# A change to a kernel

A Trainium2 kernel in Tile. Each change is traced through the code before it is run; then its result is given, and at the end why.

## The inputs

The reference program's inputs, by name, type and shape:

~~~text
L0_attn_x: float32 [4, 512, 128]
L0_attn_w_down_q: float32 [64, 128]
L0_attn_w_down_kv: float32 [64, 128]
L0_attn_w_up_q: float32 [1024, 64]
L0_attn_w_up_k: float32 [1024, 64]
L0_attn_w_up_v: float32 [1024, 64]
L0_attn_w_out: float32 [128, 1024]
L0_attn_ln_scale: float32 [128]
L0_attn_ln_bias: float32 [128]
L0_ffn_gate_w: float32 [8, 128]
L0_ffn_gate_b: float32 [8]
L0_ffn_w1: float32 [8, 128, 512]
L0_ffn_b1: float32 [8, 512]
L0_ffn_w3: float32 [8, 128, 512]
L0_ffn_b3: float32 [8, 512]
L0_ffn_w2: float32 [8, 256, 128]
L0_ffn_b2: float32 [8, 128]
L0_ffn_sw1: float32 [128, 512]
L0_ffn_sb1: float32 [512]
L0_ffn_sw3: float32 [128, 512]
L0_ffn_sb3: float32 [512]
L0_ffn_sw2: float32 [256, 128]
L0_ffn_sb2: float32 [128]
L1_attn_Wq: float32 [128, 128]
L1_attn_bq: float32 [128]
L1_attn_Wk: float32 [128, 128]
L1_attn_bk: float32 [128]
L1_attn_Wv: float32 [128, 128]
L1_attn_bv: float32 [128]
L1_attn_Wo: float32 [128, 128]
L1_attn_bo: float32 [128]
L1_attn_beta: float32 [16]
L1_ffn_router_w: float32 [8, 128]
L1_ffn_lora_down: float32 [8, 16, 128]
L1_ffn_lora_up: float32 [8, 128, 16]
L2_attn_W_q: float32 [128, 128]
L2_attn_b_q: float32 [128]
L2_attn_W_k: float32 [128, 128]
L2_attn_b_k: float32 [128]
L2_attn_W_v: float32 [128, 128]
L2_attn_b_v: float32 [128]
L2_attn_W_o: float32 [128, 128]
L2_attn_b_o: float32 [128]
L2_ffn_Wg: float32 [128, 8]
L2_ffn_W1: float32 [8, 128, 512]
L2_ffn_W2: float32 [8, 512, 128]
L3_attn_Wq: float32 [128, 128]
L3_attn_bq: float32 [128]
L3_attn_Wk: float32 [128, 128]
L3_attn_bk: float32 [128]
L3_attn_Wv: float32 [128, 128]
L3_attn_bv: float32 [128]
L3_attn_Wo: float32 [128, 128]
L3_attn_bo: float32 [128]
L3_ffn_W_r: float32 [128, 128]
L3_ffn_W_k: float32 [128, 128]
L3_ffn_W_v: float32 [128, 128]
L3_ffn_mu_r: float32 [128]
L3_ffn_mu_k: float32 [128]
~~~

## The kernel

This version passes the check below. Parts that the changes do not touch are left out, as marked.

~~~python
import math
from contextlib import ExitStack
from types import SimpleNamespace
import numpy as np
import concourse.bass as bass
import concourse.tile as tile
from concourse import mybir
from concourse._compat import with_exitstack
F32 = mybir.dt.float32
AF = mybir.ActivationFunctionType
ALU = mybir.AluOpType
AX = mybir.AxisListType
PSUM = bass.MemoryType.PSUM
P = 128
B, S, D = 4, 512, 128
NT = S // P
EPS = 1e-5
NE = 8
# ... lines 19 to 24 left out
CAP = S // NE
HID = 512
ROOM = B * S + P
def done(b):
    return (b + 1) * 2 * S // P + NE - 1
NTL = done(B - 1)
NEG = -1.0e30
WHOLE = 1.5 * 2.0**23
def shape_constants():
# ... lines 34 to 42 left out
    c["iota"] = np.broadcast_to(np.arange(NE * CAP), (P, NE * CAP))
    c["slot0"] = np.broadcast_to(CAP * np.arange(NE), (P, NE))
    c["slot01"] = np.broadcast_to((2 * CAP * np.arange(NE)[None] + CAP * np.arange(2)[:, None]).ravel(), (P, 2 * NE))
# ... lines 46 to 50 left out
    c["first"] = np.broadcast_to(NE - e, (P, NE))
# ... lines 52 to 93 left out
def laid_out(i):
# ... lines 95 to 98 left out
    w13 = [both(k).reshape(n, D, L0_I, 2).transpose(1, 0, 3, 2) for k in ("w1", "w3")]
# ... lines 100 to 105 left out
    a["w2"] = both("w2").reshape(n, 2, P, D).transpose(2, 0, 1, 3)
# ... lines 107 to 118 left out
        up.append(np.stack([w.T, swapped.T], axis=1))
# ... lines 120 to 167 left out
def tile_macaron(ctx: ExitStack, tc: tile.TileContext, a: dict, out: bass.AP):
# ... lines 169 to 174 left out
    nc.vector.tensor_reduce(top, worst, AX.X, ALU.max)
# ... lines 176 to 179 left out
    bad = look.tile([1, 1], mybir.dt.int32, tag="bad", name="bad")
# ... lines 181 to 188 left out
def program(ctx: ExitStack, tc: tile.TileContext, a: dict, out: bass.AP, worst):
# ... lines 190 to 205 left out
    def load(pool, key, shape=None, rows=None, later=None):
        src = a[key]
        shape = list(src.shape) if shape is None else shape
        t = pool.tile(shape, F32, tag="w_" + key, name="w_" + key)
# ... lines 210 to 262 left out
    def ranks(v, n):
# ... lines 264 to 272 left out
        nc.vector.tensor_reduce(rank, gt, AX.X, ALU.add)
# ... lines 274 to 281 left out
    def exps(logits, n):
        mx = tiny.tile([P, n], F32, tag="mx", name="mx")
        nc.vector.tensor_reduce(mx, logits, AX.X, ALU.max)
# ... lines 285 to 288 left out
    def to_shares(ex, n):
        sm = tiny.tile([P, n], F32, tag="sm", name="sm")
        nc.vector.tensor_reduce(sm, ex, AX.X, ALU.add)
# ... lines 292 to 301 left out
    def expert(w, work, b, e, xnT, comb):
# ... lines 303 to 309 left out
                t1 = work.tile([P, S], F32, tag="t1", name="t1", bufs=3)
# ... lines 311 to 322 left out
        for t in range(NT):
            for c in range(2):
                nc.tensor.matmul(po[:, t * P : (t + 1) * P], lhsT=h[:, c, t * P : (t + 1) * P], rhs=w["w2"][:, e, c, :], start=(c == 0), stop=(c == 1))
# ... lines 326 to 349 left out
    def by_expert(w, rooms, key):
        sorted_x, sorted_y = rooms
        I32 = mybir.dt.int32
# ... lines 353 to 356 left out
        rows = kept([P, B, 2, NT], "rows")
# ... lines 358 to 365 left out
        sent = []
        group = f"rows{key}"
        def apart(k):
            k = k.ins
            if sent:
                tc.declare_no_dep(k, group=group, reason="rows of their own")
            tc.add_to_no_dep_group(group, k)
            sent.append(k)
        def route(b, work, rows_pool=None, slow=False):
# ... lines 375 to 413 left out
            at = work.tile([P, NT, NE], F32, tag="at", name="at")
# ... lines 415 to 418 left out
            nc.vector.tensor_reduce(rows[:, b], mine, AX.X, ALU.add)
# ... lines 420 to 422 left out
            def weigh():
# ... lines 424 to 427 left out
                nc.vector.tensor_reduce(share[:, b], part, AX.X, ALU.add)
# ... lines 429 to 458 left out
        def common(b, work):
# ... lines 460 to 466 left out
                    t1 = work.tile([P, S], F32, tag="t1", name="t1", bufs=3)
# ... lines 468 to 481 left out
            for t in range(NT):
                for c in range(2):
                    nc.tensor.matmul(po[:, t * P : (t + 1) * P], lhsT=h[:, c, t * P : (t + 1) * P], rhs=w["w2"][:, NE, c, :], start=(c == 0), stop=(c == 1))
# ... lines 485 to 495 left out
        def plan(work):
# ... lines 497 to 501 left out
            for e in range(NE):
                r = nc.values_load(ibase[0:1, e : e + 1], engines=(ENG.SP,), min_val=0, max_val=ROOM * NE - P, skip_runtime_bounds_check_because="an expert's end")
# ... lines 504 to 515 left out
            first = work.tile([P, B, NE], F32, tag="first", name="first")
            nc.vector.tensor_reduce(first, low, AX.X, ALU.add)
            ahead = work.tile([P, B], F32, tag="ahead", name="ahead")
            nc.vector.tensor_reduce(ahead, made[:, :B, :], AX.X, ALU.add)
            nc.vector.tensor_tensor(first, first, ahead.unsqueeze(2).to_broadcast([P, B, NE]), ALU.add)
            lead = work.tile([P, B * NE], F32, tag="lead", name="lead")
            by = lead.rearrange("p (b e) -> p b e", b=B)
            nc.vector.tensor_tensor(by, made[:, :B, :], first, ALU.subtract)
            nc.vector.scalar_tensor_tensor(by, by, float(P), w["c_room"].unsqueeze(1).to_broadcast([P, B, NE]), ALU.mult, ALU.add)
            nc.vector.tensor_tensor(run, first, run, ALU.add)
# ... lines 526 to 534 left out
            nc.vector.tensor_reduce(who, steps, AX.X, ALU.add)
# ... lines 536 to 545 left out
            def places():
# ... lines 547 to 555 left out
                for b in range(B):
                    at = []
                    for k, table in enumerate((start, own, other)):
# ... lines 559 to 561 left out
                        nc.vector.tensor_reduce(v, mine, AX.X, ALU.add)
# ... lines 563 to 571 left out
        def tiles(work, iwho, later=()):
# ... lines 573 to 575 left out
            def fetch(u):
                xs = work.tile([P, 2, D], F32, tag="xs", name="xs", bufs=5)
                for k, i in enumerate(units[u]):
                    r = nc.values_load(iwho[0:1, 1, i : i + 1], engines=(ENG.SP,), min_val=0, max_val=ROOM * NE - P, skip_runtime_bounds_check_because="a tile's row")
                    got = nc.sync.dma_start(out=xs[:, k, :], in_=sorted_x[bass.ds(r, P), :]).ins
                    for s in sent:
# ... lines 582 to 604 left out
                nc.vector.tensor_tensor(v[:, :n], pa[:, :n, :], st[u]["t1"][:, :n], ALU.mult)
# ... lines 606 to 614 left out
            def down(u, part):
# ... lines 616 to 626 left out
                for k in range(n):
                    for c in range(2):
                        nc.tensor.matmul(py[:, k * P : (k + 1) * P], lhsT=st[u]["hT"][:, (2 * k + c) * P : (2 * k + c + 1) * P], rhs=w["w2"][:, bass.ds(st[u]["e"][k], 1), c].rearrange("p o d -> p (o d)"), start=(c == 0), stop=(c == 1))
                y = work.tile([P, 2, D], F32, tag="ys", name="ys", bufs=3)
# ... lines 631 to 661 left out
        def back(b, work, late=3):
# ... lines 663 to 666 left out
            for t in range(NT):
                for j in range(2):
                    y = work.tile([P, D], F32, tag="yg", name="yg", bufs=5)
                    nc.gpsimd.indirect_dma_start(out=y, out_offset=None, in_=sorted_y[: done(b) * P, :], in_offset=bass.IndirectOffsetOnAxis(ap=ito[:, b, j, t : t + 1], axis=0), bounds_check=done(b) * P - 1, oob_is_err=False)
                    got.append((t, j, y))
                    if len(got) > late:
# ... lines 673 to 678 left out
    def chain(*parts):
        for p in parts:
            yield from p
# ... lines 682 to 693 left out
    def l0_attn(w, work):
# ... lines 695 to 697 left out
        NP = L0_H // 2
# ... lines 699 to 702 left out
        def begin(b):
# ... lines 704 to 720 left out
            U = work.tile([P, NP, S], F32, tag="U", name="U")
# ... lines 722 to 725 left out
        def prepare(hp, cT):
# ... lines 727 to 737 left out
            for n, _ in heads_of(hp):
                nm = tiny.tile([P, NT], F32, tag="nm", name="nm", bufs=2)
                for t2 in range(NT // 2):
# ... lines 741 to 744 left out
                    nc.vector.tensor_reduce(nm[:, 2 * t2 : 2 * t2 + 2], sc, AX.X, ALU.max, negate=True)
# ... lines 746 to 754 left out
        late = []
        def attend(hp, V, U, sums):
            for n, h in heads_of(hp):
# ... lines 758 to 765 left out
                if late:
                    late.pop()()
# ... lines 768 to 777 left out
                late.append(values)
        def end(b, U, sums):
            late.pop()()
# ... lines 781 to 791 left out
        made = {0: begin(0)}
        in_turns(prepare(0, made[0][0]))
        for n, (b, hp) in enumerate(todo):
            ahead = []
            if n + 1 < len(todo):
                b1, hp1 = todo[n + 1]
                if hp1 == 0:
                    made[b1] = begin(b1)
                ahead = [prepare(hp1, made[b1][0])]
            in_turns(attend(hp, *made[b][1:]), *ahead)
            if hp == NP - 1:
                end(b, *made[b][2:])
# ... lines 804 to 853 left out
    def l0_attn_quick(w, work, head, made, first, early, late):
# ... lines 855 to 857 left out
        NP = L0_H // 2
# ... lines 859 to 875 left out
        def end(b, U, sums):
# ... lines 877 to 904 left out
        raw, qk = first
        ends, begins, side = [], [], iter(())
# ... lines 907 to 915 left out
        for n, (b, hp) in enumerate(todo):
# ... lines 917 to 922 left out
            for half in range(2):
                pTs.append(work.tile([P, 2, 2, S], F32, tag="pT", name="pT", bufs=3))
                for t in (2 * half, 2 * half + 1):
                    if t == NT - 1 and n + 1 < len(todo):
                        if n + 2 < len(todo):
                            b1, hp1 = todo[n + 2]
                            if hp1 == 0:
                                finish(chain(*begins))
# ... lines 931 to 933 left out
            if advance(ends):
                side = late(b - 1)
# ... lines 936 to 944 left out
            if advance(ends):
                side = late(b - 1)
            else:
                aside(2)
            if hp == NP - 1:
                finish(side)
                ends.append(end(b, U, sums))
# ... lines 952 to 957 left out
        finish(chain(*ends))
        return late(B - 1)
    deep = [4]
    def normed_parts(b, work, got, engine=nc.vector, bufs=None):
# ... lines 962 to 979 left out
    def lora(b, w, work):
# ... lines 981 to 994 left out
        gate = tiny.tile([P, 1], F32, tag="gate1", name="gate1", bufs=4)
        nc.vector.tensor_reduce(gate, ex[:, 0, :], AX.X, ALU.add)
# ... lines 997 to 1000 left out
        nc.scalar.activation(dT, pd, AF.Identity, scale=gate)
# ... lines 1002 to 1017 left out
    held = []
    def l1_attn(s, w, work, qkv):
# ... lines 1020 to 1038 left out
        else:
# ... lines 1040 to 1042 left out
            def add_up(m):
                nc.vector.tensor_reduce(scf[:, :, m], prs[m].rearrange("p t (h d) -> p (t h) d", d=DH), AX.X, ALU.add)
# ... lines 1045 to 1053 left out
            nc.vector.tensor_reduce(mx, scf, AX.X, ALU.max)
# ... lines 1055 to 1061 left out
            nc.vector.tensor_reduce(sm, scf, AX.X, ALU.add)
# ... lines 1063 to 1083 left out
    def l1_row(b, w, work, qkv):
        return chain(lora(b, w, work), l1_attn(b, w, work, qkv), lora(b, w, work))
    def padded_attn(n, w, work, causal):
# ... lines 1087 to 1097 left out
        def begin(b):
# ... lines 1099 to 1112 left out
        def prepare(g, xnT, got):
# ... lines 1114 to 1121 left out
            for t in range(NT):
# ... lines 1123 to 1130 left out
                for j2 in range(NJ // 2):
                    nc.vector.tensor_reduce(nm[:, t, 2 * j2 : 2 * j2 + 2, DH], sc[j2][:, :, :cols], AX.X, ALU.max, negate=True)
# ... lines 1133 to 1139 left out
        late = []
        def attend(b, g, U, qa, kT):
            pTs = [work.tile([P, 2, NT, S], F32, tag="pT", name="pT", bufs=2) for _ in range(NJ // 2)]
            for t in range(NT):
# ... lines 1144 to 1154 left out
                if t == 0 and late:
                    late.pop()()
# ... lines 1157 to 1164 left out
            late.append(values)
        def end(b, U):
            late.pop()()
# ... lines 1168 to 1182 left out
        made, ready = {0: begin(0)}, []
        in_turns(prepare(0, made[0][0], ready))
        for n, (b, g) in enumerate(todo):
            ahead, got = [], []
            if n + 1 < len(todo):
                b1, g1 = todo[n + 1]
                if g1 == 0:
                    made[b1] = begin(b1)
                ahead = [prepare(g1, made[b1][0], got)]
            in_turns(attend(b, g, made[b][1], *ready), *ahead)
            if g == NG - 1:
                end(b, made[b][1])
            ready = got
    def heads_at_once(rows, w, work, tasks, w3, late):
# ... lines 1197 to 1206 left out
        def begin(k):
# ... lines 1208 to 1268 left out
        def end(k):
# ... lines 1270 to 1282 left out
        def end_all(k):
# ... lines 1284 to 1288 left out
            xn = late().tile([P, NT, D], F32, tag="xns", name="xns", bufs=2)
            xnT = keep.tile([P, S], F32, tag=f"xnT{b}", name=f"xnT{b}")
            mixed = [late().tile([P, S], F32, tag=f"t{m}", name=f"t{m}") for m in range(2)]
            kT = late().tile([P, S], F32, tag="kT3", name="kT3")
# ... lines 1293 to 1322 left out
            for i in range(2):
                lo = max(cols[i].start, 1)
                for m in (1, 0):
                    t0 = mixed[m]
                    nc.vector.tensor_scalar(t0[:, lo : cols[i].stop], xnT[:, lo - 1 : cols[i].stop - 1], w3["nmu"][:, m : m + 1], None, ALU.mult)
                    nc.vector.scalar_tensor_tensor(t0[:, cols[i]], xnT[:, cols[i]], w3["l3_mu"][:, m : m + 1], t0[:, cols[i]], ALU.mult, ALU.add)
            xr, xk = mixed
            halves = []
            rr = late().tile([P, S], F32, tag="r3", name="r3")
            for i in range(2):
                pkr = big()
                nc.tensor.matmul(pkr[:, 0, :N], lhsT=w3["l3_wk"], rhs=xk[:, cols[i]], start=True, stop=True)
                for j, t in enumerate(tiles[i]):
                    nc.tensor.matmul(pkr[:, 1, j * P : (j + 1) * P], lhsT=xr[:, t * P : (t + 1) * P], rhs=w3["l3_wr"], start=True, stop=True)
# ... lines 1337 to 1342 left out
            for i in range(2):
                pv = spare()
                for j, t in enumerate(tiles[i]):
                    nc.tensor.matmul(pv[:, j * P : (j + 1) * P], lhsT=kT[:, t * P : (t + 1) * P], rhs=w3["l3_wv"], start=True, stop=True)
# ... lines 1347 to 1363 left out
        def add_stream(name, unit, after=(), ready=0.0, first=False):
            s = SimpleNamespace(name=name, unit=unit, after=set(after), ready=ready)
            streams.insert(0 if first else len(streams), s)
        def through_with(name, ready):
            for o in streams:
                if name in o.after:
                    o.after.discard(name)
# ... lines 1371 to 1383 left out
        def side(room):
            while room > 0:
                s = next((s for s in streams if not s.after and s.ready <= now[0]), None)
# ... lines 1387 to 1389 left out
        for name, unit, after in tasks:
            if name.startswith("begin"):
                k = int(name[5:])
                unit = begin(k)
                after = list(after) + ([f"end{k - 2}"] if k > 1 else []) + ([f"begin{k - 1}"] if k else [])
            add_stream(name, unit, after)
            if name.startswith("begin") and k < len(rows) - 1:
                add_stream(f"end{k}", end(k), [f"turn{k}.{NG - 1}"])
        todo = [(k, *s) for k in range(len(rows)) for s in steps_of(k)]
        pTs, waiting, po = {}, [], []
        i = 0
        def values():
            n = waiting.pop(0)
            k, g, parts, ends = todo[n]
# ... lines 1404 to 1407 left out
            if ends:
                U = work.tile([P, S], F32, tag="U", name="U", bufs=3)
# ... lines 1410 to 1414 left out
        while i < len(todo) or waiting or streams:
            going = i < len(todo) and todo[i][0] in made
            if going:
                busy[0] = True
                k, g, parts, ends = todo[i]
# ... lines 1420 to 1433 left out
            elif not going:
                busy[0] = False
                able = [s for s in streams if not s.after]
                s = next((s for s in able if s.ready <= now[0]), None)
                if s is None:
                    s = min(able, key=lambda s: s.ready)
# ... lines 1440 to 1449 left out
    def l2_gates(sh, m, n, gt):
        pick = tiny.tile([P, n, NE], F32, tag="pick", name="pick", bufs=1)
        nc.vector.scalar_tensor_tensor(pick, sh, 0.5, m, ALU.mult, ALU.mult)
        nc.vector.tensor_reduce(gt, pick, AX.X, ALU.add)
# ... lines 1454 to 1461 left out
        nc.tensor.matmul(before, lhsT=w["c_before"], rhs=m, start=True, stop=False)
        nc.tensor.matmul(before[:, 1:, :], lhsT=w["c_ones"], rhs=sofar, start=False, stop=True)
    def l2_slots(before, m, n, first, none):
        pos = tiny.tile([P, n, NE], F32, tag="pos", name="pos", bufs=1)
        nc.vector.tensor_tensor(pos, before, m, ALU.mult)
        place = tiny.tile([P, n], F32, tag="place", name="place", bufs=2)
        nc.vector.tensor_reduce(place, pos, AX.X, ALU.add)
        slot = tiny.tile([P, n], F32, tag="slot", name="slot", bufs=2)
        k = first.shape[1]
        split = lambda v: v.rearrange("p (i t) e -> p i t e", i=k)
        at = tiny.tile([P, n, NE], F32, tag="at2", name="at2", bufs=1)
        nc.vector.tensor_tensor(split(at), split(m), first.unsqueeze(2).to_broadcast([P, k, n // k, NE]), ALU.mult)
        nc.vector.tensor_reduce(slot, at, AX.X, ALU.add)
        nc.vector.tensor_tensor(slot, slot, place, ALU.add)
        nc.vector.tensor_scalar(place, place, float(CAP), float(none), ALU.is_ge, ALU.mult)
        nc.vector.tensor_tensor(slot, slot, place, ALU.add)
        return slot
    def l2_ffn(w, work, rows):
        routes, rest = l2_parts(w, work, rows)
        return chain(together(*routes) if len(rows) == 2 else chain(*routes), rest)
    def l2_parts(w, work, rows):
        NP = NE // 2
        NH = HID // P
        nr = len(rows)
        Xe = work.tile([P, NE, nr, CAP], F32, tag="Xe", name="Xe")
        gates = [work.tile([P, NT], F32, tag=f"gate{i}", name=f"gate{i}") for i in range(nr)]
        sent = [work.tile([P, NP, S], F32, tag=f"sent{i}", name=f"sent{i}") for i in range(nr)]
        def route(i, b):
            got = []
            yield from normed_parts(b, work, got, nc.scalar, 2)
            xn, xnT = got
            lg = tiny.tile([P, NT, NE], F32, tag="lg", name="lg", bufs=2)
            l2_shares(xnT, w, lg)
            sh = exps(lg, NT)
            yield
            to_shares(sh, NT)
            m = chosen(sh, NT, 1)
            l2_gates(sh, m, NT, gates[i])
            pp = one()
            before = pp[:, : NT * NE].rearrange("p (t e) -> p t e", t=NT)
            l2_counts(before, m, l2_sofar(m, 1)[:, 0], w)
            slot = l2_slots(before, m, NT, w["c_slot0"].unsqueeze(1), 2 * NE * CAP)
            px = one()
            ds = []
            for t in range(NT):
                d = work.tile([P, NE * CAP], F32, tag="disp", name="disp", bufs=8)
                nc.vector.tensor_scalar(d, w["c_iota"], slot[:, t : t + 1], None, ALU.is_equal)
                nc.tensor.matmul(px, lhsT=xn[:, t, :], rhs=d, start=(t == 0), stop=(t == NT - 1))
                ds.append(d)
            nc.scalar.copy(Xe[:, :, i, :], px.rearrange("p (e c) -> p e c", e=NE))
            for q in range(NP):
                pt = one()
                for t in range(NT):
                    nc.tensor.transpose(pt[:, t * P : (t + 1) * P], ds[t][:, q * P : (q + 1) * P], ident)
                nc.scalar.copy(sent[i][:, q, :], pt)
                yield
        def rest():
            EO = work.tile([P, NP, nr, D], F32, tag="EO", name="EO")
            per = 512 // (nr * CAP)
            for q in range(NP):
                hs = []
                for e in (2 * q, 2 * q + 1):
                    h = work.tile([P, NH, nr, CAP], F32, tag="h2", name="h2", bufs=3)
                    for c0 in range(0, NH, per):
                        ph = one()
                        for m in range(per):
                            c = c0 + m
                            nc.tensor.matmul(ph[:, m * nr * CAP : (m + 1) * nr * CAP], lhsT=w["l2_w1"][:, e, c * P : (c + 1) * P], rhs=Xe[:, e].rearrange("p b c -> p (b c)"), start=True, stop=True)
                        nc.scalar.activation(h[:, c0 : c0 + per].rearrange("p m b c -> p (m b c)"), ph, AF.Gelu_apprx_tanh)
                    hs.append(h)
                    yield
                po = one()
                for m in range(2):
                    for i in range(nr):
                        for c in range(NH):
                            nc.tensor.matmul(po[64 * m : 64 * m + 64, i * D : (i + 1) * D], lhsT=hs[m][:, c, i, :], rhs=w["l2_w2"][:, 2 * q + m, c, :], start=(c == 0), stop=(c == NH - 1))
                nc.vector.tensor_copy(EO[:, q].rearrange("p b d -> p (b d)"), po[:, : nr * D])
                yield
            for i, b in enumerate(rows):
                po = one()
                for t in range(NT):
                    for q in range(NP):
                        nc.tensor.matmul(po[:, t * P : (t + 1) * P], lhsT=sent[i][:, q, t * P : (t + 1) * P], rhs=EO[:, q, i, :], start=(q == 0), stop=(q == NP - 1))
                for t in range(NT):
# ... lines 1546 to 1555 stand in the diff
        nr = len(rows)
        n = nr * NT
        none = nr * NE * CAP
        tag = lambda s: f"{s}_{nr}"
        lg = work.tile([P, n, NE], F32, tag=tag("lg"), name="lg2")
        gates.append(work.tile([P, n], F32, tag=tag("gate"), name="gate2", bufs=2))
        islot.append(work.tile([P, n], mybir.dt.int32, tag=tag("islot"), name="islot", bufs=2))
        gates, islot = gates[0], islot[0]
        xns = [keep.tile([P, NT, D], F32, tag="xn", name="xns", bufs=3) if nr == 1 else work.tile([P, NT, D], F32, tag=tag("xns"), name="xns", bufs=2) for _ in range(nr)]
        for b, xn in zip(rows, xns):
            finish(layernorm_parts(x[b], xn))
            yield 0.0, 5.0, 3.7
        xnTs = []
        for b, xn in zip(rows, xns):
            xnT = keep.tile([P, S], F32, tag=f"xnT{b}", name=f"xnT{b}")
            nc.scalar.copy(xnT, transposed(xn))
            xnTs.append(xnT)
            yield 0.5, 0.9, 0.0
        for i in range(nr):
            l2_shares(xnTs[i], w, lg[:, i * NT : (i + 1) * NT, :])
            if i < nr - 1:
                yield 0.9, 0.0, 0.2
        sh = to_shares(exps(lg, n), n)
        best = tiny.tile([P, n], F32, tag="best", name="best", bufs=1)
        nc.vector.tensor_reduce(best, sh, AX.X, ALU.max)
        nc.vector.tensor_scalar(gates, best, 0.5, None, ALU.mult)
        order = tiny.tile([P, n, NE], F32, tag="order", name="order", bufs=1)
        nc.vector.tensor_tensor(order, sh, wide(best, n), ALU.is_equal)
        nc.vector.tensor_tensor(order, order, w["c_first"].unsqueeze(1).to_broadcast([P, n, NE]), ALU.mult)
        nc.vector.tensor_reduce(best, order, AX.X, ALU.max)
        m = work.tile([P, n, NE], F32, tag=tag("chosen"), name="chosen2")
        nc.vector.tensor_tensor(m, order, wide(best, n), ALU.is_equal)
        sofar = l2_sofar(m, nr)
        yield 0.9, 5.0, 3.0
        pp = one()
        before = pp[:, : n * NE].rearrange("p (t e) -> p t e", t=n)
        for i in range(nr):
            r = slice(i * NT, (i + 1) * NT)
            l2_counts(before[:, r, :], m[:, r, :], sofar[:, i], w)
        first = w["c_slot01"].rearrange("p (i e) -> p i e", i=2) if nr == 2 else w["c_slot0"].unsqueeze(1)
        slot = l2_slots(before, m, n, first, 4 * none)
        nc.vector.tensor_tensor(slot, slot, w["c_spare"] if nr == 2 else w["c_spare0"], ALU.min)
        nc.vector.tensor_copy(islot, slot)
        yield 0.9, 2.5, 1.6
        for i in range(nr):
            for t in range(NT):
                k = nc.gpsimd.indirect_dma_start(out=xs[:, :], out_offset=bass.IndirectOffsetOnAxis(ap=islot[:, i * NT + t : i * NT + t + 1], axis=0), in_=xns[i][:, t, :], in_offset=None, bounds_check=2 * none - 1, oob_is_err=False).ins
                if sent:
                    tc.declare_no_dep(k, group=key, reason="slots of their own")
                tc.add_to_no_dep_group(key, k)
# ... lines 1606 to 1612 stand in the diff
        nr = len(rows)
# ... lines 1614 to 1626 stand in the diff
            for j in range(4):
                nc.tensor.transpose(pt[:, j * P : (j + 1) * P], X[:, 4 * q + j, :], ident)
            nc.vector.tensor_copy(flat[:, 512 * q : 512 * q + 512], pt)
# ... lines 1630 to 1636 stand in the diff
                ph = spare().rearrange("p (j c m) -> p j c m", j=2, c=NH)
            for j in range(2):
                for c in range(NH):
                    nc.tensor.matmul(ph[:, j, c, :], lhsT=w["l2_w1"][:, 2 * q + j, c * P : (c + 1) * P], rhs=XT[:, 2 * q + j, :], start=True, stop=True)
            nc.vector.tensor_copy(h, ph)
            hs.append(h)
            yield 1.8, 0.0 if q < NE // 2 - 1 else 2.0, 0.6 * nr
        for h in hs:
            nc.scalar.activation(h, h, AF.Gelu_apprx_tanh)
        yield 0.0, 2.5 + 2.0 * nr, 0.0
        if nr == 2:
            for q in range(2):
                y = work.tile([P, 4, D], F32, tag=tag("y"), name="y", bufs=2)
                for j2 in range(2):
                    py = spare()
                    for j in range(2):
                        e = 4 * q + 2 * j2 + j
                        for c in range(NH):
                            nc.tensor.matmul(py[:, j * D : (j + 1) * D], lhsT=hs[e // 2][:, e % 2, c, :], rhs=w["l2_w2"][:, e, c, :], start=(c == 0), stop=(c == NH - 1))
                    nc.vector.tensor_copy(y[:, 2 * j2 : 2 * j2 + 2, :], py[:, : 2 * D].rearrange("p (e d) -> p e d", e=2))
                    if j2:
# ... lines 1658 to 1664 stand in the diff
                    for c in range(NH):
                        for j in range(2):
                            nc.tensor.matmul(py[64 * j : 64 * j + 64, q * D : (q + 1) * D], lhsT=hs[2 * q2 + q][:, j, c, :], rhs=w["l2_w2"][:, 4 * q2 + 2 * q + j, c, :], start=(c == 0), stop=(c == NH - 1), tile_position=(0, 64 * j))
                nc.vector.tensor_copy(y[:, 2 * q2 : 2 * q2 + 2, :], py[:, : 2 * D].rearrange("p (q d) -> p q d", q=2))
# ... lines 1669 to 1674 stand in the diff
            v = x[rows[i]][:, t, :]
# ... lines 1676 to 1682 stand in the diff
                    add()
                yield 0.0, 1.1, 0.3
        while late:
            add()
        yield 0.0, 2.0, 0.7
    def l3_others(w, pool):
        nmu = pool.tile([P, 2], F32, tag="nmu", name="nmu")
        nc.vector.tensor_scalar(nmu, w["l3_mu"], -1.0, 1.0, ALU.mult, ALU.add)
        w["nmu"] = nmu
    def l3_ffn(b, w, get, last):
        work = get()
        mu, nmu = w["l3_mu"], w["nmu"]
        xn = work.tile([P, NT, D], F32, tag="xns", name="xns", bufs=2)
        finish(layernorm_parts(x[b], xn))
        yield 0.0, 5.0, 3.7
        xnT = keep.tile([P, S], F32, tag=f"xnT{b}", name=f"xnT{b}")
        nc.scalar.copy(xnT, transposed(xn))
        mixed = []
        for m in (1, 0):
            t0 = work.tile([P, S], F32, tag=f"t{m}", name=f"t{m}")
            nc.vector.memset(t0[:, 0:1], 0.0)
            nc.vector.tensor_scalar(t0[:, 1:], xnT[:, : S - 1], nmu[:, m : m + 1], None, ALU.mult)
            nc.vector.scalar_tensor_tensor(t0, xnT, mu[:, m : m + 1], t0, ALU.mult, ALU.add)
            mixed.append(t0)
        xk, xr = mixed
        yield 0.5, 3.2, 2.3
        pk = spare()
        nc.tensor.matmul(pk, lhsT=w["l3_wk"], rhs=xk, start=True, stop=True)
        kT = work.tile([P, S], F32, tag="kT3", name="kT3")
        nc.scalar.activation(kT, pk, AF.Relu)
        nc.vector.tensor_tensor(kT, kT, kT, ALU.mult)
        yield 0.9, 1.1, 0.3
        pr = spare()
        for t in range(NT):
            nc.tensor.matmul(pr[:, t * P : (t + 1) * P], lhsT=xr[:, t * P : (t + 1) * P], rhs=w["l3_wr"], start=True, stop=True)
        r = work.tile([P, S], F32, tag="r3", name="r3")
        nc.scalar.activation(r, pr, AF.Tanh, scale=0.5)
        yield 0.9, 1.1, 0.3
        pv = spare()
        for t in range(NT):
            nc.tensor.matmul(pv[:, t * P : (t + 1) * P], lhsT=kT[:, t * P : (t + 1) * P], rhs=w["l3_wv"], start=True, stop=True)
        nc.vector.scalar_tensor_tensor(r, r, 1.0, pv, ALU.add, ALU.mult)
        nc.vector.scalar_tensor_tensor(x[b], quads(r), 0.25, x[b], ALU.mult, ALU.add)
        if last:
            nc.sync.dma_start(out=out[b * S : (b + 1) * S, :].rearrange("(t p) d -> p t d", p=P), in_=x[b])
        yield 0.9, 1.8, 1.4
    def loads(pool, keys, bcast=(), later=None):
        w = {k: load(pool, k, later=later) for k in keys}
        for k in bcast:
            w[k] = load(pool, k, [P, a[k].shape[1]], rows=P, later=later)
        return w
    def l1_weights(pool):
        w1 = loads(pool, ["router_w", "lora_down", "lora_up", "c_own", "l1_wqkv", "l1_wo"], ["l1_bqkv", "l1_bo", "l1_beta"])
        l1_scaled(w1, pool)
        return w1
    def sub(f, w, *args):
        with tc.tile_pool(name="work", bufs=1, reuse_waits="tile") as work:
            f(w, work, *args)
    attn_keys = ["w_down", "w_up_qk", "w_out", "ln_scale", "ln_bias", "c_rope"]
    with tc.tile_pool(name="w0", bufs=1, reuse_waits="tile") as wp:
        if worst is None:
            w0 = loads(wp, ["gate_w", "w13", "b1", "b3", "w2", "b2", "c_ones"] + attn_keys, ["gate_b"])
            wv = wp.tile([P, L0_H * L0_DH], F32, tag="w_up_v", name="w_up_v")
            nc.sync.dma_start(out=wv[64:128, :], in_=a["w_up_v"])
            nc.sync.dma_start(out=wv[:L0_H, :], in_=a["c_pair"])
            w0["w_up_v"] = w0["c_pair"] = wv
            sub(l0_ffn, w0)
            sub(l0_attn, w0)
            sub(l0_ffn, w0)
        else:
            w0 = loads(wp, ["gate_w", "c_before", "c_ones", "c_room"], ["gate_b"])
            behind, later = [], []
            head = tc.alloc_tile_pool(name="attn", bufs=1, reuse_waits="tile")
            w0.update(loads(head, [k for k in attn_keys if k != "w_up_qk"] + ["c_pick0", "c_spread0"], later=behind))
            w0["w_up_qk"] = head.tile([P, L0_H * L0_DH], F32, tag="w_up_qk", name="w_up_qk")
            behind.append((w0["w_up_qk"], a["w_up_qk"][:, 0, :]))
            w0.update(loads(wp, ["w13", "bs", "w2", "b2_wide"], later=later))
            later += behind
            dram = ctx.enter_context(tc.tile_pool(name="rooms", bufs=1, space=bass.MemoryType.DRAM))
            rooms = [dram.tile([r, D], F32, tag=t, name=t) for t, r in (("sorted_x", ROOM * NE), ("sorted_y", NTL * P))]
            pair_rooms = [[dram.tile([4 * S, D], F32, tag=t, name=t) for t in (f"pair_x{i}", f"pair_y{i}")] for i in range(2)]
            row_rooms = [[dram.tile([2 * S, D], F32, tag=t, name=t) for t in (f"row_x{b}", f"row_y{b}")] for b in range(B)]
            with tc.tile_pool(name="work", bufs=1, reuse_waits="tile") as work:
# ... lines 1766 to 1773 left out
                mix = by_expert(w0, rooms, 1)
                routes = [mix.route(b, wp, work if b == B - 1 else None) for b in range(B)]
                shared = [mix.common(b, work) for b in range(B)]
                fold = mix.fold()
                rest = chain(fold, *shared)
# ... lines 1779 to 1784 left out
                finish(chain(*routes))
                iwho, places = mix.plan(work)
# ... lines 1787 to 1796 left out
                first, second = chain(places, mix.back(0, wp), l0_begin(0, w0, head, made, 1), projected()), mix.back(1, wp)
                for _ in mix.tiles(work, iwho, later[3:]):
                    if not mix.ready(0):
                        step(places)
                    elif next(first, first) is first and mix.ready(1):
                        step(second)
                values_to_outputs(w0, pairs)
                finish(chain(first, second))
                zeros = work.tile([P, D], F32, tag="zeros", name="zeros")
                nc.gpsimd.memset(zeros, 0.0)
                for px, py in pair_rooms:
                    for e in range(NE):
                        nc.sync.dma_start(out=px[e * P : (e + 1) * P, :], in_=zeros)
                        nc.sync.dma_start(out=py[2 * S + e * P : 2 * S + (e + 1) * P, :], in_=zeros)
                for px, py in row_rooms:
                    for e in range(NT):
                        nc.sync.dma_start(out=px[e * P : (e + 1) * P, :], in_=zeros)
                        nc.sync.dma_start(out=py[S + e * P : S + (e + 1) * P, :], in_=zeros)
            mix2 = by_expert(w0, rooms, 2)
            with tc.tile_pool(name="work", bufs=1, reuse_waits="tile") as work:
                with tc.manual_schedule(engines={mybir.EngineType.PE}):
                    rest = l0_attn_quick(w0, work, head, made, pair01, [iter(())] + [mix.back(b, wp) for b in range(2, B)], lambda b: mix2.route(b, wp, slow=(b < B - 1)))
            head.release()
            right = [tc.alloc_tile_pool(name=n, bufs=k, side="right", reuse_waits="tile") for n, k in (("tiny2", 4), ("w1", 1))]
            w1 = l1_weights(right[1])
            with tc.tile_pool(name="work", bufs=1, reuse_waits="tile") as work:
                w0.update(loads(work, ["c_place", "c_stride"]))
                with tc.tile_pool(name="common", bufs=1, side="right", reuse_waits="tile") as cw:
                    shared = [mix2.common(b, cw) for b in range(B)]
                    in_turns(rest, chain(*shared[:3]))
                    iwho, places = mix2.plan(work)
                    finish(shared[3])
                smalls.append(right[0])
                right.append(tc.alloc_tile_pool(name="l1", bufs=1, side="right", reuse_waits="tile"))
                deep[0] = 3
                qkv = [None] * B
                l1 = [chain(mix2.back(b, right[2]), l1_row(b, w1, right[2], qkv)) for b in range(B)]
                live = list(range(B))
                for _ in mix2.tiles(work, iwho):
                    step(places)
                    for b in live[:3]:
                        if mix2.ready(b) and next(l1[b], live) is live:
                            live.remove(b)
    with tc.tile_pool(name="w13", bufs=1, reuse_waits="tile") as wp:
        if worst is None:
            smalls.append(ctx.enter_context(tc.tile_pool(name="tiny2", bufs=4, side="right")))
        behind = []
        w2 = loads(wp, ["c_ones", "c_before", "l2_wg", "c_slot0", "c_slot01", "c_spare", "c_spare0", "c_first"], later=behind)
        w2.update(loads(wp, ["l2_w1", "l2_w2"], later=behind))
        wa = loads(wp, ["c_sel", "c_back"] if worst is None else ["c_turn", "c_tri"], later=behind)
        if worst is None:
            wa.update(loads(wp, ["c_mask_qk", "c_mask_kq"], later=behind))
        s = "" if worst is None else "s"
        for n in ("l2", "l3"):
            wa.update(loads(wp, [f"{n}_{k}" for k in ("wq" + s, "wk" + s, "wv", "wo" + s, "bq" + s, "bk" + s)], [f"{n}_bv", f"{n}_bo"], later=behind))
        w3 = loads(wp, ["l3_mu"], later=behind)
        for k in "rkv":
            w3["l3_w" + k] = load(wp, "l3f_w" + k, later=behind)
        for t, src in behind:
            nc.sync.dma_start(out=t, in_=src)
        l3_others(w3, wp)
        if worst is None:
            def rows_of_l1(w, work):
                w1, qkv = l1_weights(work), [None] * B
                finish(chain(*[l1_row(b, w1, work, qkv) for b in range(B)]))
            sub(rows_of_l1, None)
        if worst is None:
            for n, causal in (("l2", True), ("l3", False)):
                def mixture(w, work):
                    w["c_iota"] = load(work, "c_iota")
                    finish(l2_ffn(w, work, range(B)))
                sub(mixture, w2)
                if not causal:
                    sub(lambda w, work: finish(chain(*[l3_ffn(b, w, lambda: work, False) for b in range(B)])), w3)
                sub(lambda w, work: padded_attn(n, w, work, causal), wa)
            sub(lambda w, work: finish(chain(*[l3_ffn(b, w, lambda: work, True) for b in range(B)])), w3)
        else:
            rows = [(n, b, causal) for n, causal in (("l2", True), ("l3", False)) for b in range(B)]
            with tc.tile_pool(name="work", bufs=1, reuse_waits="tile") as work:
                pools = []
                def late():
                    return pools[0]
                def change():
                    for p in reversed(right[1:]):
                        p.release()
# ... lines 1882 to 1900 stand in the diff
                late().release()
            right[0].release()
def kernel(**inputs):
    import concourse.bacc as _bacc
    from concourse.bass_utils import run_bass_kernel_spmd as _run
    nc = _bacc.Bacc("TRN2", target_bir_lowering=False, num_devices=1)
    arrays, args = {}, {}
    for name, v in laid_out({k: np.asarray(v) for k, v in inputs.items()}).items():
        arrays[f"in_{name}"] = v
        args[name] = nc.dram_tensor(f"in_{name}", v.shape, mybir.dt.from_np(v.dtype), kind="ExternalInput").ap()
    out = nc.dram_tensor("out", (B * S, D), F32, kind="ExternalOutput").ap()
    with tile.TileContext(nc) as tc:
        tile_macaron(tc, args, out)
    r = _run(nc, [arrays], core_ids=[0])
    return r.results[0]["out"].reshape(B, S, D)
~~~

## The check

Each version is built for the chip and then run in the instruction-level simulator with its race detector on. The run must end, and the outputs must be finite and agree with the reference within bounds. A version can fail by a data race, a semaphore race, a deadlock, NaN or inf, wrong values, a read of memory that it has not written, or a refusal by the build. The simulator fills memory that was never written with NaN and refuses most reads of bytes that still belong to an earlier tile. Tile gives a tile its slot at its first write; tiles of one tag take their slots in the order in which the code first writes them, while other ready work may be reordered; a deadlock over slots is found when the kernel is built.

## Change 1, to the kernel above

~~~diff
--- before.py
+++ after.py
@@ -1546,10 +1546,10 @@
                     nc.vector.scalar_tensor_tensor(x[b][:, t, :], po[:, t * P : (t + 1) * P], gates[i][:, t : t + 1], x[b][:, t, :], ALU.mult, ALU.add)
                 yield
         return [route(i, b) for i, b in enumerate(rows)], rest()
-    def l2_mixed(w, get, rows, rooms, key):
+    def l2_mixed(w, get, rows, rooms, key, bufs):
         sent = []
         gates, islot = [], []
-        return l2_sent(w, get, rows, rooms, key, sent, gates, islot), l2_taken(w, get, rows, rooms, sent, gates, islot)
+        return l2_sent(w, get, rows, rooms, key, sent, gates, islot), l2_taken(w, get, rows, rooms, sent, bufs), l2_added(get, rows, rooms, gates, islot)
     def l2_sent(w, get, rows, rooms, key, sent, gates, islot):
         work = get()
         xs, ys = rooms
@@ -1606,7 +1606,7 @@
                 sent.append(k)
                 if t % 2:
                     yield 0.0, 2.1, 0.0
-    def l2_taken(w, get, rows, rooms, sent, gates, islot):
+    def l2_taken(w, get, rows, rooms, sent, bufs):
         work = get()
         xs, ys = rooms
         NH = HID // P
@@ -1614,13 +1614,12 @@
         none = nr * NE * CAP
         nq = none // P
         tag = lambda s: f"{s}_{nr}"
-        gates, islot = gates[0], islot[0]
-        X = work.tile([P, nq, D], F32, tag=tag("X"), name="X", bufs=2)
+        X = work.tile([P, nq, D], F32, tag=tag("X"), name="X", bufs=2 * bufs)
         ld = nc.sync.dma_start(out=X, in_=xs[:none, :].rearrange("(q p) d -> p q d", p=P)).ins
         for k in sent:
             tc.add_manual_dep(ld, k.name, mybir.DependencyInfo(mybir.DependencyClass.Sync, mybir.DependencyReason.DATA), reason="all tokens' slots")
         yield 0.0, 5.0, 0.0
-        XT = work.tile([P, NE, nr * CAP], F32, tag=tag("X"), name="XT", bufs=2)
+        XT = work.tile([P, NE, nr * CAP], F32, tag=tag("X"), name="XT", bufs=2 * bufs)
         flat = XT.rearrange("p e c -> p (e c)")
         for q in range(nr):
             pt = spare()
@@ -1630,7 +1629,7 @@
             yield 0.5, 1.0, 0.7
         hs = []
         for q in range(NE // 2):
-            h = work.tile([P, 2, NH, nr * CAP], F32, tag=tag("hr"), name="hr", bufs=NE // 2)
+            h = work.tile([P, 2, NH, nr * CAP], F32, tag=tag("hr"), name="hr", bufs=bufs * NE // 2)
             if nr == 2:
                 ph = big().rearrange("p j (c m) -> p j c m", c=NH)
             else:
@@ -1658,7 +1657,7 @@
                         nc.sync.dma_start(out=ys[4 * q * P : (4 * q + 4) * P, :].rearrange("(e p) d -> p e d", p=P), in_=y)
                     yield 1.8, 0.0 if j2 == 0 or q == 0 else 5.0, 0.5
         else:
-            y = work.tile([P, NE // 2, D], F32, tag=tag("X"), name="y", bufs=2)
+            y = work.tile([P, NE // 2, D], F32, tag=tag("X"), name="y", bufs=2 * bufs)
             for q2 in range(2):
                 py = spare()
                 for q in range(2):
@@ -1669,6 +1668,12 @@
                 if q2:
                     nc.sync.dma_start(out=ys[:none, :].rearrange("(q p) d -> p q d", p=P), in_=y)
                 yield 1.8, 5.0 if q2 else 0.0, 0.5
+    def l2_added(get, rows, rooms, gates, islot):
+        work = get()
+        ys = rooms[1]
+        nr = len(rows)
+        none = nr * NE * CAP
+        gates, islot = gates[0], islot[0]
         late = []
         def add():
             i, t, y = late.pop(0)
@@ -1676,7 +1681,7 @@
             tc.keep_in_program_order(nc.vector.scalar_tensor_tensor(v, y, gates[:, i * NT + t : i * NT + t + 1], v, ALU.mult, ALU.add))
         for i in range(nr):
             for t in range(NT):
-                y = work.tile([P, D], F32, tag=tag("yg"), name="yg", bufs=4)
+                y = work.tile([P, D], F32, tag=f"yg_{nr}", name="yg", bufs=4)
                 nc.gpsimd.indirect_dma_start(out=y, out_offset=None, in_=ys[:, :], in_offset=bass.IndirectOffsetOnAxis(ap=islot[:, i * NT + t : i * NT + t + 1], axis=0), bounds_check=2 * none - 1, oob_is_err=False)
                 late.append((i, t, y))
                 if len(late) > 2:
@@ -1882,19 +1887,22 @@
                     pools.append(tc.alloc_tile_pool(name="late", bufs=1, side="right", reuse_waits="tile"))
                     yield 0.0, 0.0, 0.0
                 tasks = []
+                def mixture(n, b, after):
+                    first = n < B
+                    send, take, add = l2_mixed(w2, (lambda: work) if first else late, (b,), row_rooms[b], f"slots{n}", 1 if first else 2)
+                    tasks.append((f"send{n}", send, [after] + ([] if first else ["change"]) + ([f"send{n - 1}"] if n else [])))
+                    k = n - 1 if first else n - 2
+                    tasks.append((f"take{n}", take, [f"send{n}"] + ([f"take{k}"] if k >= 0 else [])))
+                    tasks.append((f"mix{n}", add, [f"take{n}"] + ([f"mix{n - 1}"] if n else [])))
                 for b in range(B):
                     tasks.append((f"first{b}", l1[b] if b in live else iter(()), ["first0"] if b == 3 else []))
-                    send, take = l2_mixed(w2, lambda: work, (b,), row_rooms[b], f"slots{b}")
-                    tasks.append((f"send{b}", send, [f"first{b}"] + ([f"send{b - 1}"] if b else [])))
-                    tasks.append((f"mix{b}", take, [f"send{b}"] + ([f"mix{b - 1}"] if b else [])))
+                    mixture(b, b, f"first{b}")
                     tasks.append((f"begin{b}", None, [f"mix{b}"]))
                 tasks.append(("change", change(), [f"first{b}" for b in range(B)]))
-                for i in range(2):
-                    ends = [f"end{2 * i}", f"end{2 * i + 1}"]
-                    tasks.append((f"mixes{i}", chain(*l2_mixed(w2, late, (2 * i, 2 * i + 1), pair_rooms[i], f"slots01{i}")), ends + ["change"] + (["mixes0"] if i else [])))
-                    for b in (2 * i, 2 * i + 1):
-                        tasks.append((f"channels{b}", l3_ffn(b, w3, late, False), [f"mixes{i}"] + ([f"channels{b - 1}"] if b else [])))
-                        tasks.append((f"begin{B + b}", None, [f"channels{b}"]))
+                for b in range(B):
+                    mixture(B + b, b, f"end{b}")
+                    tasks.append((f"channels{b}", l3_ffn(b, w3, late, False), [f"mix{B + b}", "change"] + ([f"channels{b - 1}"] if b else [])))
+                    tasks.append((f"begin{B + b}", None, [f"channels{b}"]))
                 tasks += [(f"channels{B + b}", l3_ffn(b, w3, late, True), [f"end{B + b}", f"channels{B + b - 1}"]) for b in range(B - 1)]
                 with tc.manual_schedule(engines={mybir.EngineType.PE}):
                     heads_at_once(rows, wa, work, tasks, w3, late)
~~~

### Trace

1. The hunks, in order.
- `l2_mixed` gains `bufs` and returns three generators: send, take, add.
- `l2_taken` loses `gates, islot`, gains `bufs`.
- Tag `X_1` (tiles X, XT) gets `2 * bufs` slots.
- Tag `hr_1` gets `bufs * NE // 2` slots.
- Tile `y` of the `nr == 1` branch, tag `X_1`, gets `2 * bufs`.
- New `l2_added` takes the gather-and-add tail; it reads `ys`, `gates[0]`, `islot[0]`.
- Tag `yg_{nr}` is spelled out, bufs 4 as before.
- Task list: `mixture(n, b, after)` builds `send{n}`, `take{n}`, `mix{n}`. The second round (n = 4..7) now runs per row, in pool `late`, on DRAM tiles `row_rooms[b]` instead of `pair_rooms[i]`.

2. Names. `l2_added` defines `work`, `ys`, `nr`, `none`, `gates`, `islot`, `late`; the tail uses these and `x`, `rows`. It is a generator, so `gates[0]` is evaluated at its first step, after `take{n}`, after `send{n}` has run `gates.append(...)`. The lambda `tag` is replaced at its one use in the tail. No name is unbound.

3. Task graph. n = 0: send0 after first0; take0 after send0 (k = -1); mix0 after take0. n = 4: send4 after end0, change, send3; k = 2, take4 after send4, take2; mix4 after take4, mix3. n = 5: take5 after send5, take3. n = 7: take7 after send7, take5; mix7 after take7, mix6. `begin4` waits on channels0 and, from `heads_at_once`, on end2 and begin3. channels0 waits on mix4, which needs send4, which needs end0. Every name exists and each edge points to an earlier row or stage, so the stream loop has no cycle.

4. Slots of `X_1` in `late`: 4 slots, three tiles per take (X, XT, y), at most two takes interleaved since take{n} follows take{n-2}. Worst order: X4, X5, XT4, XT5 fill all four. y4 then needs a release. X4 is last read by the transposes `nc.tensor.transpose(..., X[:, 4 * q + j, :], ident)`, traced before XT4's copy, hence before y4's first write. X4's slot comes free without waiting on anything later. X6 is traced only after take4 is wholly traced, so X4, XT4, y4 have all their readers behind it. In pool `work`, bufs = 1 gives 2 slots with takes in series (k = n - 1), the same ring X, XT, y with y taking X's slot.

5. Tag `hr_1`: `bufs * NE // 2` = 8 in `late`, four tiles per take, two takes: 8 live at most. In `work` it is 1 * 8 // 2 = 4, one take at a time. Enough in both.

6. Tags `gate_1`, `islot_1`, bufs 2, written in send{n}, last read in mix{n}. In `late`, could send6 write a third tile before mix4 is traced? send6 waits on end2, send5, change, not on mix4. If traced so, the DVE write `nc.vector.tensor_scalar(gates, best, 0.5, ...)` of send6 must wait for mix4's adds, later in trace. Only PE is under `manual_schedule`; DVE and GpSimd work may be reordered. mix4's adds need take4's PE matmuls. If those are traced after send6's `l2_counts` matmuls, these depend on `m`, not on `gates`, so PE does not block. `tc.keep_in_program_order` on the adds has a meaning not printed. end2 comes a full row of attention after end1 and two after end0, so mix4 is likely traced first; the timing code is left out. A slot deadlock is possible, not shown.

7. Space. Per partition in `late`, old nr = 2: `X_2` 2 × 8 × 128 × 4 = 8 KiB, `hr_2` 4 × 2 × 4 × 128 × 4 = 16 KiB, `y_2` 4 KiB, `xns_2` 4 KiB. New nr = 1: `X_1` 4 × 2 KiB = 8 KiB, `hr_1` 8 × 2 KiB = 16 KiB, `xn` comes from `keep`. The pool shrinks. PSUM use is `spare()` instead of `big()`.

8. DRAM contents. `none` = 1 × 8 × 64 = 512; row rooms have 2 × 512 = 1024 rows; `bounds_check = 1023` is in range. `px[0:512]` and `py[512:1024]` are zeroed once. In round two `xs[:512]` holds round-one tokens in unfilled slots: finite, processed, and never gathered, since tokens gather only their own slot. Over-capacity tokens go to the spare rows through `c_spare0` and read zeros from `ys[512:]`, which no take writes (`ys[:none, :]`). Capacity stays 64 per row and expert, as in the pair form. Values are unchanged and no NaN enters.

9. The new access: reuse of `row_x{b}`. Accesses in trace order: zero DMAs, four scatters of send{b} (group `slots{b}`), the load `ld` of take{b}, four scatters of send{4+b} (group `slots{4+b}`), the load of take{4+b}. The first scatter of send{4+b} has empty `sent`, so no `declare_no_dep`; it keeps its tracked dependencies on earlier accesses of `xs[:, :]`, including the read `ld`. Scatters two to four declare no dependency only against group `slots{4+b}`, which holds only round-two scatters. Does their write-after-read against the old `ld` survive? The declaration names the group, so edges to `ld` are not dropped. Besides, a data chain orders them: `ld` → transposes → matmuls → `ys` store → gathers → add into `x[b]` → attention end{b} → `layernorm_parts(x[b], xn)` → scatter reading `xns`. Each link is a completion wait, so the old load and, through the `add_manual_dep` on `ld`, all old scatters are complete first. The Trainium skill's page "DMA: Bandwidth & Descriptors" says only the completion semaphore orders DMAs; here that wait is present at each DMA link.

10. The second load. `for k in sent: tc.add_manual_dep(ld, k.name, ...)` runs when take{4+b} starts, after send{4+b} is fully traced, with a fresh `sent` of four scatters. All four are waited on.

11. Reuse of `row_y{b}`. The round-two store to `ys[:512]` overwrites rows read by the round-one gathers of mix{b}. Those gathers feed the adds into `x[b]`, upstream of the store by the chain of step 9, and both are plain tracked accesses of one DRAM tile. Gathers of mix{4+b} read `ys[:, :]` and are traced after the store because mix follows take: a tracked read-after-write.

12. Order on `x[b]`. mix{4+b} adds after send{4+b} has read `x[b]`; channels{b} waits on mix{4+b}; begin{4+b} on channels{b}. `xnT{b}` and `xn` (bufs 3, `keep`) are released after the scatters and transposes of their own send, and sends run in series. `spare()` tiles of interleaved takes are each written and copied out between two yields, so none is held across a switch.

13. Weighing. No fault is certain. The riskiest new access is the round-two scatter into `row_x{b}` over the round-one load and scatters; it is closed by the fresh key `f"slots{n}"`, the dependency chain through `x[b]`, and the `add_manual_dep` on `ld`. The remaining risk is a slot deadlock on the two-slot `gate_1` and `islot_1` if send{n+2} is traced ahead of mix{n}, which the spacing of the `end{b}` tasks makes unlikely. The forecast is a pass.

Verdict before the run: it passes the check (chance of passing: 77 in 100).

### Result

The version deadlocked.

~~~text
DeadlockException: Deadlock detected!
Tile t1_10489 (needed by I-10490, InstMemset from kernel.py::1708) is waiting for a slot of tag 't1' (without tag= or offset=, a tile's tag is its name) of pool 'late' (bufs=1); all of that tag's slots are held by t1_10115.
Tile t0_10493 (needed by I-10494, InstMemset from kernel.py::1708) is waiting for a slot of tag 't0' (without tag= or offset=, a tile's tag is its name) of pool 'late' (bufs=1); all of that tag's slots are held by t0_10119.
Tile gate2_9737 (needed by I-9970, InstTensorScalarPtr from kernel.py::1581) is waiting for a slot of tag 'gate_1' of pool 'late' (bufs=2); all of that tag's slots are held by gate2_8993, gate2_9403.
If the tiles on a line above must be live at the same time, raise bufs= for their tag or give some of them another tag.
  line 1920, in kernel: with tile.TileContext(nc) as tc:
~~~

## Trying a fix

Step 6 found it: gate2_9737 is send6's third `gate_1` tile; gate2_8993 and gate2_9403 are send4's and send5's. Its one error: `m` does wait, because `best`, which that write reads, is overwritten afterwards. `mix{n - 2}` must precede `send{n}`; one edge covers `islot_1` and both pools.

~~~diff
--- before.py
+++ after.py
@@ -1891,5 +1891,5 @@
                     first = n < B
                     send, take, add = l2_mixed(w2, (lambda: work) if first else late, (b,), row_rooms[b], f"slots{n}", 1 if first else 2)
-                    tasks.append((f"send{n}", send, [after] + ([] if first else ["change"]) + ([f"send{n - 1}"] if n else [])))
+                    tasks.append((f"send{n}", send, [after] + ([] if first else ["change"]) + ([f"send{n - 1}"] if n else []) + ([f"mix{n - 2}"] if n % B > 1 else [])))
                     k = n - 1 if first else n - 2
                     tasks.append((f"take{n}", take, [f"send{n}"] + ([f"take{k}"] if k >= 0 else [])))
~~~

With the edge, the adds that last read a gate tile are traced before the third write of its tag, so the wait points backwards. `mix4` needs only `take4` and `mix3`, neither of which needs `send6`, so the graph stays free of cycles. No space is added. The later trace position of the sends may meet another slot wait in left-out code; the `t1` and `t0` lines look like consequences. A pass is likely. Chance of passing: 80 in 100.

The patched version passed the check.

The run confirms that ordering `mix{n - 2}` ahead of `send{n}` cures the fault for the check; the patched version was not run on a chip. It does not prove the PE link or the rows: "`gate2_9737` is send6's" is an inference, as the message names no row. The edge covers more than the gate write: even the layernorm of `send{n}` is now traced after `mix{n - 2}`. Four slots each for `gates` and `islot` are another place, untested in these tries.

## Why change 1 failed

The rule comes from the message: tiles of one tag that must live together need as many slots. Otherwise the release of an earlier tile must not need the next first write, nor work that has to wait behind it. Tracing the last use of the earlier tile ahead of that write is one way to ensure this. Before the change, `late` held only two pair tiles for two slots, and for the four row tiles in `work` no task edge put `mix{b - 2}` ahead of `send{b}`; their trace order is set in lines left out.

On a chip. The build stops while the instructions are being ordered, so no program exists and nothing reaches a chip.

The trace in hindsight. Step 6 found the right tag and the missing edge ("send6 waits on end2, send5, change, not on mix4"), which the patched version supplies. It then closed the PE link wrongly: it followed only the values that feed `m` and not the reuse of a tile that the stalled write reads, though the printed lines of `l2_sent` show both.

Steps 6 and 13 next relied on the spacing of the `end{b}` tasks, and no printed line makes `mix4` be traced within it. The deadlock speaks against "mix4 is likely traced first": a holder whose `mix` is wholly traced ahead does not need the stalled write in order to free its slot. So "Its one error" in the try counts one too few.

The new `k = n - 2` and the doubled `X_1` and `hr_1` slots show that overlap of rows was intended, while `gate_1` and `islot_1`, which live longer, kept two slots. The sums of step 7 recount correctly, and the DRAM reuse of steps 9 to 11 stands in the patched version.

To carry over. When a change splits a stage into separately scheduled tasks so that rows overlap, count for each tag that lives across the split how many tiles the task edges allow at once, against its bufs. Follow a stalled first write through overwrites of its inputs, not only through its outputs, to any engine held in traced order.
